# Residual and output hand-offs in both stages start from a primed semaphore count, and a wait on the context-transpose path is dropped

A Trainium2 kernel in raw Bass, reviewed for correctness before it was run.

## The reference

~~~python
import numpy as np
import jax
import jax.numpy as jnp
def _softmax(x, axis=-1):
    return jax.nn.softmax(x, axis=axis)
def _gelu(x):
    return jax.nn.gelu(x, approximate=True)
def _silu(x):
    return jax.nn.silu(x)
def _sigmoid(x):
    return jax.nn.sigmoid(x)
def _layernorm(x, axis=-1, eps=1e-05):
    m = jnp.mean(x, axis=axis, keepdims=True)
    v = jnp.var(x, axis=axis, keepdims=True)
    return (x - m) / jnp.sqrt(v + eps)
def _scatter_add(tgt, idx, src, axis=0):
    return tgt.at[idx].add(src)
def _segment_sum(src, seg, n):
    return jax.ops.segment_sum(src, seg, n)
kernel_name = 'mk_sandwich_d1_jaxref_r4_d12b7d'
def setup_inputs(seed: int=0):
    np.random.seed(seed)
    _w = jnp.asarray
    def _L0_attn_setup():
        import jax, jax.numpy as jnp
        import numpy as np
        import math
        N_HEADS = 16
        DIM = 256
        B, S = (2, 512)
        def _split_heads(x, n_heads):
            b, s, d = x.shape
            dh = d // n_heads
            return x.reshape(b, s, n_heads, dh).transpose(0, 2, 1, 3)
        key = jax.random.key(seed)
        ks = jax.random.split(key, 9)
        std = 0.02
        inp = {'query': jax.random.normal(ks[0], (B, S, DIM), dtype=jnp.float32), 'mask': jnp.ones((B, S), dtype=jnp.int64), 'q_w': jax.random.normal(ks[1], (DIM, DIM), dtype=jnp.float32) * std, 'q_b': jnp.zeros((DIM,), dtype=jnp.float32), 'k_w': jax.random.normal(ks[2], (DIM, DIM), dtype=jnp.float32) * std, 'k_b': jnp.zeros((DIM,), dtype=jnp.float32), 'v_w': jax.random.normal(ks[3], (DIM, DIM), dtype=jnp.float32) * std, 'v_b': jnp.zeros((DIM,), dtype=jnp.float32), 'out_w': jax.random.normal(ks[4], (DIM, DIM), dtype=jnp.float32) * std, 'out_b': jnp.zeros((DIM,), dtype=jnp.float32)}
        return inp
    _L0_attn_in = _L0_attn_setup()
    def _L0_ffn_setup():
        import jax, jax.numpy as jnp
        import numpy as np
        B, L, D = (4, 256, 256)
        E, H, K = (16, 128, 8)
        EPS = 1e-12
        def _l2norm(v, axis=-1):
            n = jnp.sqrt(jnp.sum(v * v, axis=axis, keepdims=True))
            return v / jnp.maximum(n, EPS)
        if __name__ == '__main__':
            out = reference(**setup_inputs())
            print(out.shape)
        key = jax.random.key(seed)
        ks = jax.random.split(key, 8)
        s = lambda fan_in: 1.0 / np.sqrt(fan_in)
        return {'x': jax.random.normal(ks[0], (B, L, D), jnp.float32), 'gate_w': jax.random.normal(ks[1], (E, D), jnp.float32) * s(D), 'w_gate': jax.random.normal(ks[2], (E, D, H), jnp.float32) * s(D), 'w_up': jax.random.normal(ks[3], (E, D, H), jnp.float32) * s(D), 'w_down': jax.random.normal(ks[4], (E, H, D), jnp.float32) * s(H), 'sw_gate': jax.random.normal(ks[5], (D, H), jnp.float32) * s(D), 'sw_up': jax.random.normal(ks[6], (D, H), jnp.float32) * s(D), 'sw_down': jax.random.normal(ks[7], (H, D), jnp.float32) * s(H)}
    _L0_ffn_in = _L0_ffn_setup()
    _d = {'L0_attn_query': _L0_attn_in['query'], 'L0_attn_mask': _L0_attn_in['mask'], 'L0_attn_q_w': _L0_attn_in['q_w'], 'L0_attn_q_b': _L0_attn_in['q_b'], 'L0_attn_k_w': _L0_attn_in['k_w'], 'L0_attn_k_b': _L0_attn_in['k_b'], 'L0_attn_v_w': _L0_attn_in['v_w'], 'L0_attn_v_b': _L0_attn_in['v_b'], 'L0_attn_out_w': _L0_attn_in['out_w'], 'L0_attn_out_b': _L0_attn_in['out_b'], 'L0_ffn_gate_w': _L0_ffn_in['gate_w'], 'L0_ffn_w_gate': _L0_ffn_in['w_gate'], 'L0_ffn_w_up': _L0_ffn_in['w_up'], 'L0_ffn_w_down': _L0_ffn_in['w_down'], 'L0_ffn_sw_gate': _L0_ffn_in['sw_gate'], 'L0_ffn_sw_up': _L0_ffn_in['sw_up'], 'L0_ffn_sw_down': _L0_ffn_in['sw_down']}
    _x0 = _d['L0_attn_query']
    _d['L0_attn_query'] = jax.random.normal(jax.random.fold_in(jax.random.key(seed), 1), (8, 1024, 256), dtype=_x0.dtype)
    del _x0
    return _d
def reference(L0_attn_query, L0_attn_mask, L0_attn_q_w, L0_attn_q_b, L0_attn_k_w, L0_attn_k_b, L0_attn_v_w, L0_attn_v_b, L0_attn_out_w, L0_attn_out_b, L0_ffn_gate_w, L0_ffn_w_gate, L0_ffn_w_up, L0_ffn_w_down, L0_ffn_sw_gate, L0_ffn_sw_up, L0_ffn_sw_down):
    def _L0_attn_ref(query, mask, q_w, q_b, k_w, k_b, v_w, v_b, out_w, out_b):
        import jax, jax.numpy as jnp
        import numpy as np
        import math
        N_HEADS = 16
        DIM = 256
        B, S = (2, 512)
        def _split_heads(x, n_heads):
            b, s, d = x.shape
            dh = d // n_heads
            return x.reshape(b, s, n_heads, dh).transpose(0, 2, 1, 3)
        b, s, d = query.shape
        h = N_HEADS
        dh = d // h
        scale = math.sqrt(dh)
        q = _split_heads(query @ q_w.T + q_b, h) / scale
        k = _split_heads(query @ k_w.T + k_b, h)
        v = _split_heads(query @ v_w.T + v_b, h)
        scores = jnp.einsum('bhqd,bhkd->bhqk', q, k)
        attn = jax.nn.softmax(scores.astype(jnp.float32), axis=-1).astype(query.dtype)
        ctx = jnp.einsum('bhqk,bhkd->bhqd', attn, v)
        ctx = ctx.transpose(0, 2, 1, 3).reshape(b, s, d)
        out = ctx @ out_w.T + out_b
        return out
    def _L0_ffn_ref(x, gate_w, w_gate, w_up, w_down, sw_gate, sw_up, sw_down):
        import jax, jax.numpy as jnp
        import numpy as np
        B, L, D = (4, 256, 256)
        E, H, K = (16, 128, 8)
        EPS = 1e-12
        def _l2norm(v, axis=-1):
            n = jnp.sqrt(jnp.sum(v * v, axis=axis, keepdims=True))
            return v / jnp.maximum(n, EPS)
        if __name__ == '__main__':
            out = reference(**setup_inputs())
            print(out.shape)
        b, l, d = x.shape
        xf = x.reshape(-1, d)
        logits = _l2norm(xf) @ _l2norm(gate_w).T
        scores = jax.nn.sigmoid(logits)
        topk_scores, topk_idx = jax.lax.top_k(scores, K)
        topk_w = topk_scores / jnp.sum(topk_scores, axis=-1, keepdims=True)
        combine = jnp.sum(jax.nn.one_hot(topk_idx, E, dtype=xf.dtype) * topk_w[..., None], axis=1)
        g = jnp.einsum('nd,edh->neh', xf, w_gate)
        u = jnp.einsum('nd,edh->neh', xf, w_up)
        y = jnp.einsum('neh,ehd->ned', jax.nn.silu(g) * u, w_down)
        routed = jnp.einsum('ned,ne->nd', y, combine)
        shared = jax.nn.silu(xf @ sw_gate) * (xf @ sw_up) @ sw_down
        return (routed + shared).reshape(b, l, d)
    x = L0_attn_query
    x = x + _layernorm(_L0_attn_ref(_layernorm(x, axis=-1), L0_attn_mask, L0_attn_q_w, L0_attn_q_b, L0_attn_k_w, L0_attn_k_b, L0_attn_v_w, L0_attn_v_b, L0_attn_out_w, L0_attn_out_b), axis=-1)
    x = x + _layernorm(_L0_ffn_ref(_layernorm(x, axis=-1), L0_ffn_gate_w, L0_ffn_w_gate, L0_ffn_w_up, L0_ffn_w_down, L0_ffn_sw_gate, L0_ffn_sw_up, L0_ffn_sw_down), axis=-1)
    return x
_drawn_inputs = setup_inputs
def setup_inputs(seed=0):
    import zlib
    import numpy as np
    out = dict(_drawn_inputs(seed))
    spreads = {'L0_attn_q_b': (0.0, 0.8),
     'L0_attn_k_b': (0.0, 0.8),
     'L0_attn_v_b': (0.0, 0.1),
     'L0_attn_out_b': (0.0, 0.1)}
    factors = {'L0_attn_q_w': 4.492, 'L0_attn_k_w': 4.438}
    for name, (base, spread) in spreads.items():
        noise = np.random.default_rng([zlib.crc32(name.encode()), seed]).standard_normal(out[name].shape)
        drawn = base * np.exp(spread * noise) if base else spread * noise
        out[name] = jnp.asarray(drawn.astype(out[name].dtype))
    for name, factor in factors.items():
        out[name] = (out[name] * factor).astype(out[name].dtype)
    return out
~~~

## The kernel before

This version passed the check below.

Parts that the change does not touch are left out, as marked.

~~~python
import concourse.bass as bass
from concourse import mybir
from contextlib import ExitStack
BATCHES, SEQ, D = 8, 1024, 256
HEADS = 16
DH = D // HEADS
CH = 128
CHUNKS = SEQ // CH
HALF = SEQ // 2
HC = HALF // CH
KD = D // 128
QUADS = HEADS // 4
STEPS = 2 * QUADS
UNITS = STEPS * CHUNKS
VW = DH + 1
EXPERTS, HID, TOPK = 16, 128, 8
ALL_E = EXPERTS + 1
TOKENS = BATCHES * SEQ
GROUP = 512
GROUPS = TOKENS // GROUP
EPS = 1e-5
RSQRT_SEED = 0x5F3759DF
# ... lines 23 to 25 left out
ALU = mybir.AluOpType
ACT = mybir.ActivationFunctionType
AX_X = mybir.AxisListType.X
PARTS = [(0, 0), (1, 0), (0, 1)]
JOBS = {
# ... lines 31 to 41 left out
PER_BATCH = {"XT": 4, "QK": 8, "V": 4, "SH": 8, "OT": 8, "CT": 4, "OP": 4}
def wait_apart(engine, semaphore, value, passed):
    engine.wait_ge(semaphore, value)
    engine.sem_inc(passed, 1)
def attention_stage(nc, x, x1, wq, wk, wv, wo, biases, ob, ident_dram):
# ... lines 47 to 49 left out
    with ctx:
        def sb(name, shape, dt=F32):
            return ctx.enter_context(nc.sbuf_tensor(name, shape, dt))
        def pb(name, shape):
            return ctx.enter_context(nc.psum_tensor(name, shape, F32))
        def sem(name):
            return ctx.enter_context(nc.semaphore(name))
# ... lines 57 to 120 left out
        o_stored = sem("o_stored")
        job_ready = {k: sem(f"{k}_ready") for k in PER_BATCH}
        job_read = {k: sem(f"{k}_read") for k in PER_BATCH}
        job_hi = {k: sem(f"{k}_hi") for k in ("XT", "QK", "CT")}
        def nth(kind, B, i):
            return B * PER_BATCH[kind] + (i + 1)
        STACK_INC = 16 * 28
        block = ctx.enter_context(nc.Block())
        @block.sync
        def _(sp):
# ... lines 131 to 139 left out
            def load_stack(B, q, first):
                sp.wait_ge(job_read["QK"], nth("QK", B, 7))
                if not first:
                    sp.wait_ge(st_ready, 2 * (UNITS * (B - 1) + 16 * (q + 1)))
                for j in range(4):
# ... lines 145 to 147 left out
                    Q, K = q_stack[q][j // 2], k_stack[q][j // 2]
                    for dst, rows, part in ((Q, 0, compact["q"][0]), (Q, 16, compact["q"][1]), (Q, 48, compact["q"][0]),
                                            (K, 0, compact["k"][0]), (K, 16, compact["k"][0]), (K, 48, compact["k"][1])):
                        sp.dma_start(dst[base + rows:base + rows + DH, :].bitcast(F32),
                                     part[src, m, :].bitcast(F32)).then_inc(stack_loaded[q], 16)
                    sp.dma_start(Q[base + 32:base + 33, :].bitcast(F32),
                                 Q[base + 33:base + 34, :].bitcast(F32)).then_inc(stack_loaded[q], 16)
            def load_shift(B, s):
                q, f = (s // 2) % QUADS, s % 2
                sp.wait_ge(job_read["SH"], nth("SH", B, s))
                for j in range(4):
                    row = 64 * (j % 2) + 32
                    sp.dma_start(q_stack[q][j // 2][row:row + 1, f * HALF:(f + 1) * HALF].bitcast(F32),
                                 shift_row[f][HC * j:HC * (j + 1), :].bitcast(F32)).then_inc(shift_loaded, 16)
            def load_residual(B, f):
                if not (isinstance(B, int) and B == 0 and f == 0):
                    wait_apart(sp, x1_stored, 16 * (2 * B + f), passed["sp"])
                sp.dma_start(x_res[:, :, :], xv[:, bass.ds(B * CHUNKS + f * HC, HC), :]).then_inc(res_loaded, 16)
            def store_x1(B, f):
                wait_apart(sp, x1_ready, 2 * B + f + 1, passed["sp"])
                sp.dma_start(x1v[:, bass.ds(B * CHUNKS + f * HC, HC), :], x_res[:, :, :]).then_inc(x1_stored, 16)
            for q in range(3):
                sp.wait_ge(stacks_set, 5 * (q + 1))
                load_stack(0, q, True)
            load_shift(0, 0)
            def batch(b, first, last):
                if first:
                    sp.wait_ge(stacks_set, 5 * QUADS)
                load_stack(b, 3, first)
                if not first:
                    load_residual(b - 1, 0)
                if not last:
                    wait_apart(sp, job_ready["XT"], nth("XT", b, 3), passed["sp"])
                    load_x(b + 1)
                load_shift(b, 1)
                if not first:
                    store_x1(b - 1, 0)
# ... lines 185 to 192 left out
                    load_stack(b + 1, 0, False)
                    load_stack(b + 1, 1, False)
                load_shift(b, 6)
                load_shift(b, 7)
                if not last:
                    load_stack(b + 1, 2, False)
                    load_shift(b, 8)
            batch(0, True, False)
            with sp.Fori(1, BATCHES - 1) as b:
                batch(b, False, False)
            batch(BATCHES - 1, False, True)
            load_residual(BATCHES - 1, 0)
            store_x1(BATCHES - 1, 0)
            load_residual(BATCHES - 1, 1)
            store_x1(BATCHES - 1, 1)
            sp.wait_ge(x1_stored, 16 * 2 * BATCHES)
        @block.tensor
        def _(pe):
            mm = nc.tensor.matmul
            before = []
            def st(U, s, kc, new_step):
                q, f = s // 2, s % 2
                if new_step is not None:
                    pe.wait_ge(shift_loaded, 64 * (new_step + 1))
                for p in range(2):
                    if not (isinstance(U, int) and U == 0):
                        pe.wait_ge(exp_done, 2 * (U - 1) + p + 1)
                    for e in range(2):
                        rows = slice(64 * e, 64 * e + 64)
                        last = mm(st_bank[p][:, e, :], k_stack[q][p][rows, kc * CH:(kc + 1) * CH],
                                  q_stack[q][p][rows, f * HALF:(f + 1) * HALF], start=True, stop=True)
# ... lines 224 to 235 left out
            def pv(U, S, s, kc):
# ... lines 237 to 240 left out
                for j in range(4):
                    last = mm(o_bank[32 * j:32 * j + 32, :], v_quad[q][:, kc, VW * j:VW * j + 32],
                              probs[0 if kc % 2 == 0 else 1][:, j, :], start=(kc == 0), stop=(kc == CHUNKS - 1))
                last.then_inc(pv_done, 1)
            def job(kind, B, i):
                if before:
                    k0, B0, i0 = before.pop()
                    pe.wait_ge(job_read[k0], nth(k0, B0, i0))
                before.append((kind, B, i))
                if kind == "XT":
# ... lines 251 to 255 left out
                elif kind == "QK":
                    half, n, m = i // 4, "qk"[i // 2 % 2], i % 2
                    pe.wait_ge(job_read["XT"], nth("XT", B, 2 * half + 1))
                    steps = [(k, a, w) for k in range(KD) for a, w in PARTS]
                    for t, (k, a, w) in enumerate(steps):
                        last = mm(job_bank[:, :], w_parts[n][w][:, k, m * 128:(m + 1) * 128],
                                  xT[a][:, k, half * HALF:(half + 1) * HALF], start=(t == 0), stop=(t == len(steps) - 1))
                elif kind == "V":
                    pe.wait_ge(job_read["XT"], nth("XT", B, 3))
                    steps = [(k, a, w) for k in range(KD) for a, w in PARTS]
                    for c in (2 * i, 2 * i + 1):
# ... lines 267 to 269 left out
                elif kind == "SH":
                    pe.wait_ge(row_max_ready, nth("SH", B, i))
                    last = nc.tensor.transpose(job_bank[0:4 * HC, 0:CH], row_max[:, :], ident[:, :])
                elif kind == "OT":
                    pe.wait_ge(o_stored, nth("OT", B, i))
                    for c in range(HC):
                        last = nc.tensor.transpose(job_bank[:, c * CH:(c + 1) * CH], o_sb[:, c * CH:(c + 1) * CH], ident[:, :])
                elif kind == "CT":
                    f, k = i // 2, i % 2
                    pe.wait_ge(job_read["OT"], nth("OT", B, 6 + f))
                    for c in range(HC):
                        last = nc.tensor.transpose(job_bank[:, c * CH:(c + 1) * CH],
                                                   ctx_tok[f][:, c, k * 128:(k + 1) * 128], ident[:, :])
                else:
                    f, h = i // 2, i % 2
                    pe.wait_ge(job_read["CT"], nth("CT", B, 2 * f + 1))
                    steps = [(k, a, w) for k in range(KD) for a, w in PARTS]
                    for c in (2 * h, 2 * h + 1):
                        for t, (k, a, w) in enumerate(steps):
                            last = mm(job_bank[:, (c % 2) * D:(c % 2 + 1) * D], cT[a][:, k, c * CH:(c + 1) * CH],
                                      w_parts["o"][w][:, k, :], start=(t == 0), stop=(t == len(steps) - 1))
                last.then_inc(job_ready[kind], 1)
            pe.wait_ge(const_loaded, 16 * 8)
            for i in range(4):
# ... lines 294 to 307 left out
            def batch(b, first, last):
# ... lines 309 to 311 left out
                for u in range(UNITS):
                    s, kc = u // CHUNKS, u % CHUNKS
                    U, S = UNITS * b + u, STEPS * b + s
# ... lines 315 to 327 left out
                    if u in JOBS:
                        kind, off, i = JOBS[u]
                        if not (off == -1 and first or off == 1 and last or last and kind == "SH" and i == STEPS):
                            job(kind, b + off, i)
                    if maxima:
# ... lines 333 to 340 left out
            for i in range(2):
                job("OP", BATCHES - 1, i)
            for i in range(2, 4):
                job("CT", BATCHES - 1, i)
            for i in range(2, 4):
                job("OP", BATCHES - 1, i)
        @block.scalar
        def _(act):
            def job(kind, B, i):
                act.wait_ge(job_ready[kind], nth(kind, B, i))
                if kind == "XT":
                    half, k = i // 2, i % 2
                    if not (isinstance(B, int) and B == 0):
                        act.wait_ge(job_ready["V"], nth("V", B - 1, 3))
                    nc.scalar.activation(xT[0][:, k, half * HALF:(half + 1) * HALF], job_bank[:, :],
                                         ACT.Identity).then_inc(job_hi["XT"], 1)
                elif kind == "QK":
                    half, n, m = i // 4, i // 2 % 2, i % 2
                    if i == 0 and not (isinstance(B, int) and B == 0):
                        act.wait_ge(stack_loaded[3], STACK_INC * B)
                    nc.scalar.activation(compact["qk"[n]][0][:, m, half * HALF:(half + 1) * HALF], job_bank[:, :],
                                         ACT.Identity, bias=bias[:, n, m:m + 1]).then_inc(job_hi["QK"], 1)
                elif kind == "V":
                    if i == 0 and not (isinstance(B, int) and B == 0):
                        act.wait_ge(v_copied, QUADS * B)
                    nc.scalar.activation(v_stage[:, 2 * i:2 * i + 2, :, 0:DH],
                                         job_bank[:, :].rearrange("p (c h d) -> p c h d", c=2, h=HEADS),
                                         ACT.Copy).then_inc(job_read["V"], 1)
                elif kind == "CT":
                    k = i % 2
                    if i >= 2 or not (isinstance(B, int) and B == 0):
                        act.wait_ge(job_ready["OP"], nth("OP", B, 1) if i >= 2 else nth("OP", B - 1, 3))
                    nc.scalar.activation(cT[0][:, k, :], job_bank[:, :], ACT.Identity,
                                         bias=bias[:, 2, k:k + 1]).then_inc(job_hi["CT"], 1)
            act.wait_ge(weights_split, 9)
            act.wait_ge(bias_set, 2)
            act.wait_ge(ones_set, 1)
            for i in range(4):
                job("XT", 0, i)
            for i in range(8):
                job("QK", 0, i)
            for i in range(4):
                job("V", 0, i)
            def store_o(S):
                act.wait_ge(pv_done, CHUNKS * S)
                if not (isinstance(S, int) and S == 1):
                    act.wait_ge(job_ready["OT"], S - 1)
                nc.scalar.activation(o_sb[:, :], o_bank[:, :], ACT.Copy).then_inc(o_stored, 1)
            def batch(b, first, last):
                for u in range(UNITS):
                    s, kc = u // CHUNKS, u % CHUNKS
                    U, S = UNITS * b + u, STEPS * b + s
# ... lines 393 to 400 left out
                    if u - 1 in JOBS:
                        kind, off, i = JOBS[u - 1]
                        if kind in ("XT", "QK", "V", "CT") and not (off == -1 and first or off == 1 and last):
                            job(kind, b + off, i)
            batch(0, True, False)
# ... lines 406 to 412 left out
        def _(dve):
            v = nc.vector
            LN_X = CHUNKS + 12
            LN_A = HC + 12
# ... lines 417 to 437 left out
            def ln_x_aggr(B, c):
                wait_apart(dve, ln_x_chain, LN_X * B + c + 1, passed["dve"])
                v.bn_aggr(mv_x[:, c, :], stats[:, c, :]).then_inc(mean_x_ready, 1)
            def ln_x_rstd(B, n):
# ... lines 442 to 444 left out
            def ln_a_stats(B, i):
                f, h = i // 2, i % 2
                H = 2 * B + f
                for c in (2 * h, 2 * h + 1):
                    v.bn_stats(stats_a[:, c, :], attn_out[:, c, :]).then_inc(ln_a_chain, 1)
                for c in (2 * h, 2 * h + 1):
                    wait_apart(dve, ln_a_chain, LN_A * H + c + 1, passed["dve"])
                    v.bn_aggr(mv_a[:, c, :], stats_a[:, c, :]).then_inc(mean_a_ready, 1)
            def ln_a_rstd(B, f, n):
                H = 2 * B + f
# ... lines 455 to 465 left out
            def combine_maxima(S, f):
                dve.wait_ge(smax_read, 32 * (S + 1))
                if not (isinstance(S, int) and S == 0):
                    dve.wait_ge(job_ready["SH"], S)
                v.tensor_tensor(row_max[:, :], score_max[f][:, :, 0], score_max[f][:, :, 1],
                                ALU.max).then_inc(row_max_ready, 1)
            def job(kind, B, i):
                if kind in ("XT", "QK", "CT"):
                    dve.wait_ge(job_hi[kind], nth(kind, B, i))
                    if kind == "XT":
                        half, k = i // 2, i % 2
                        at = (slice(None), k, slice(half * HALF, (half + 1) * HALF))
                        v.tensor_tensor(xT[1][at], job_bank[:, :], xT[0][at].bitcast(F32),
                                        ALU.subtract).then_inc(job_read[kind], 1)
                    else:
                        if kind == "QK":
                            half, n, m = i // 4, i // 2 % 2, i % 2
                            at = (slice(None), m, slice(half * HALF, (half + 1) * HALF))
                            hi, lo, col = compact["qk"[n]][0][at], compact["qk"[n]][1][at], bias[:, n, m:m + 1]
                        else:
                            k = i % 2
                            hi, lo, col = cT[0][:, k, :], cT[1][:, k, :], bias[:, 2, k:k + 1]
# ... lines 488 to 490 left out
                if kind == "V":
                    return
                dve.wait_ge(job_ready[kind], nth(kind, B, i))
                if kind == "SH":
                    f = i % 2
                    S = STEPS * B + i
                    if not (isinstance(S, int) and S < 2):
                        dve.wait_ge(shift_loaded, 64 * (S - 1))
                    v.tensor_scalar(shift_row[f][:, :], job_bank[0:4 * HC, 0:CH], -1.0, None,
                                    ALU.mult).then_inc(job_read["SH"], 1)
                elif kind == "OT":
                    q, f = i // 2, i % 2
                    S = STEPS * B + i
                    o4 = job_bank[:, :].rearrange("p (c j w) -> p c j w", c=HC, j=4)
                    v.reciprocal(recip[:, :, :, :], o4[:, :, :, DH:DH + 1]).then_inc(recip_ready, 1)
                    if q == 0 and not (isinstance(B, int) and B == 0):
                        dve.wait_ge(job_ready["CT"], nth("CT", B - 1, 2 * f + 1))
                    dve.wait_ge(recip_ready, S + 1)
                    v.tensor_tensor(ctx_tok[f][:, :, 64 * q:64 * q + 64].rearrange("p c (j w) -> p c j w", j=4),
                                    o4[:, :, :, 0:DH], recip[:, :, :, :].to_broadcast([128, HC, 4, DH]),
                                    ALU.mult).then_inc(job_read["OT"], 1)
                else:
                    f, h = i // 2, i % 2
                    if h == 0 and not (isinstance(B, int) and B == 0 and f == 0):
                        dve.wait_ge(x1_ready, 2 * B + f)
                    v.tensor_tensor(attn_out[:, 2 * h:2 * h + 2, :], job_bank[:, :].rearrange("p (c d) -> p c d", c=2),
                                    out_bias[:, :, :], ALU.add).then_inc(job_read["OP"], 1)
                    dve.wait_ge(job_read["OP"], nth("OP", B, i))
                    ln_a_stats(B, i)
            v.memset(v_stage[:, :, :, :], 1.0).then_inc(ones_set, 1)
            for c in range(CHUNKS):
                ln_x_stats(0, c)
            for c in range(CHUNKS):
                ln_x_aggr(0, c)
            for n in range(12):
                ln_x_rstd(0, n)
            dve.wait_ge(const_loaded, 16 * 8)
            v.tensor_scalar(scaled[:, :, :], w_raw["q"], DH ** -0.5, None, ALU.mult).then_inc(weights_split, 1)
            v.tensor_scalar(bias[:, 0, :], bias_raw[:, 0, :], DH ** -0.5, None, ALU.mult).then_inc(bias_set, 1)
            v.tensor_copy(bias[:, 1:3, :], bias_raw[:, 1:3, :]).then_inc(bias_set, 1)
# ... lines 531 to 550 left out
            def batch(b, first, last):
                for u in range(UNITS):
                    s, kc = u // CHUNKS, u % CHUNKS
                    S = STEPS * b + s
                    maxima = s + 2 < STEPS or not last
                    if kc == 0 and not (last and s == STEPS - 1):
                        combine_maxima(S + 1, (s + 1) % 2)
                    if u - 1 in JOBS:
                        kind, off, i = JOBS[u - 1]
                        if not (off == -1 and first or off == 1 and last or last and kind == "SH" and i == STEPS):
                            job(kind, b + off, i)
                    if maxima:
# ... lines 563 to 570 left out
                    if not last and 1 <= u <= 8:
                        ln_x_aggr(b + 1, u - 1)
                    if not first and (6 <= u <= 8 or 12 <= u <= 14):
                        for n in range(2, 4):
                            ln_a_rstd(b - 1, int(u >= 12), 4 * ((u - 6) % 6) + n)
# ... lines 576 to 583 left out
            for f in range(2):
                job("CT", BATCHES - 1, 2 * f)
                job("CT", BATCHES - 1, 2 * f + 1)
                job("OP", BATCHES - 1, 2 * f)
                job("OP", BATCHES - 1, 2 * f + 1)
                for n in range(12):
                    ln_a_rstd(BATCHES - 1, f, n)
        @block.gpsimd
        def _(pool):
# ... lines 593 to 598 left out
            def norm_x(B):
                wait_apart(pool, ln_x_chain, (CHUNKS + 12) * (B + 1), passed["pool"])
                for c in range(CHUNKS):
                    g.tensor_scalar(x_in[:, c, :], x_in[:, c, :], mv_x[:, c, 0:1], rstd_x[:, c:c + 1],
                                    ALU.subtract, ALU.mult).then_inc(x_normed, 1)
            def copy_v(B, q, first):
                wait_apart(pool, job_read["V"], nth("V", B, 3), passed["pool"])
                if not first:
                    wait_apart(pool, pv_done, UNITS * (B - 1) + 16 * (q + 1), passed["pool"])
                g.tensor_copy(v_quad[q][:, :, 0:4 * VW].rearrange("p c (h w) -> p c h w", h=4),
                              v_stage[:, :, 4 * q:4 * q + 4, :]).then_inc(v_copied, 1)
            def residual(B, f):
                H = 2 * B + f
                wait_apart(pool, ln_a_chain, (HC + 12) * (H + 1), passed["pool"])
                for c in range(HC):
                    g.tensor_scalar(attn_out[:, c, :], attn_out[:, c, :], mv_a[:, c, 0:1], rstd_a[:, c:c + 1],
                                    ALU.subtract, ALU.mult).then_inc(pool_chain, 1)
                wait_apart(pool, res_loaded, 16 * (H + 1), passed["pool"])
                wait_apart(pool, pool_chain, HC * (H + 1), passed["pool"])
                g.tensor_tensor(x_res[:, :, :], attn_out[:, :, :], x_res[:, :, :], ALU.add).then_inc(x1_ready, 1)
            set_stacks(0)
            norm_x(0)
            for q in range(1, QUADS):
                set_stacks(q)
            wait_apart(pool, stacks_set, 5 * QUADS, passed["pool"])
            for q in range(3):
                copy_v(0, q, True)
            def batch(b, first, last):
                copy_v(b, 3, first)
                if not first:
                    residual(b - 1, 0)
                if not last:
                    norm_x(b + 1)
                if not first:
                    residual(b - 1, 1)
                if not last:
                    for q in range(3):
                        copy_v(b + 1, q, False)
            batch(0, True, False)
            with pool.Fori(1, BATCHES - 1) as b:
                batch(b, False, False)
            batch(BATCHES - 1, False, True)
            residual(BATCHES - 1, 0)
            residual(BATCHES - 1, 1)
def expert_stage(nc, x1, out, comb_dram, gate_w, w_gate, w_up, w_down, sw_gate, sw_up, sw_down, ident_dram):
    x1v = x1.rearrange("(n p) d -> p n d", p=CH)
    outv = out.rearrange("(n p) d -> p n d", p=CH)
    GC = GROUP // CH
    WC = 3 * D
    ctx = ExitStack()
    with ctx:
        def sb(name, shape, dt=F32):
            return ctx.enter_context(nc.sbuf_tensor(name, shape, dt))
        def pb(name, shape):
            return ctx.enter_context(nc.psum_tensor(name, shape, F32))
        def sem(name):
            return ctx.enter_context(nc.semaphore(name))
# ... lines 656 to 692 left out
        names = """f_const_loaded w_hi_ready w_split gate_ready gate_chain gate_sq_ready gT_ready gT_hi gT_read
            f_x_loaded f_x_normed ln_chain f_mean_ready xT_ready xT_hi_ready xT_read sq_ready norm_chain
            lg_ready lg_read tanh_ready route_chain cbT_ready cbT_read comb_stored
            gu_ready silu_done gated_done h_done h_hi_done h_ready down_done y_stored y_chain y_mean_ready
            y_normed f_res_loaded out_ready out_stored""".split()
        S = {n: sem(n) for n in names}
        w_loaded = [sem(f"w_loaded{i}") for i in range(2)]
        cb_loaded = [sem(f"cb_loaded{i}") for i in range(4)]
        passed = {e: sem(f"f_passed_{e}") for e in ("dve", "pool", "sp")}
        block = ctx.enter_context(nc.Block())
        INTERLEAVE = 4
        LN = GC + 12
        ROUTE = 1 + 2 * GC + 4
        @block.sync
        def _(sp):
            def load_w(e):
                if e >= 2:
                    sp.wait_ge(S["w_split"], e - 1)
                if e < EXPERTS:
                    parts = (w_gate[e], w_up[e], w_down[e])
                else:
                    parts = (sw_gate, sw_up, sw_down)
                r = w_raw[e % 2]
# ... lines 716 to 719 left out
                sp.dma_start(r[:, 2 * D:3 * D], parts[2]).then_inc(w_loaded[e % 2], 16)
            def load_x(g):
                sp.dma_start(x_in[:, :, :], x1v[:, bass.ds(g * GC, GC), :]).then_inc(S["f_x_loaded"], 16)
            def store_comb(g):
                wait_apart(sp, S["cbT_read"], g + 1, passed["sp"])
                sp.dma_start(comb_dram[:, bass.ds(g * GROUP, GROUP)], combT[:, :]).then_inc(S["comb_stored"], 16)
            def load_cb(g, e):
                if e == 0:
                    wait_apart(sp, S["comb_stored"], 16 * (g + 1), passed["sp"])
                n = EXPERTS * g + e
                if not (isinstance(n, int) and n < 4):
                    wait_apart(sp, S["h_done"], n - 3, passed["sp"])
                sp.dma_start(cb[e % 4][:, :],
                             comb_dram[e, bass.ds(g * GROUP, GROUP)].partition_broadcast(128)).then_inc(cb_loaded[e % 4], 16)
            def load_res(g):
                if not (isinstance(g, int) and g == 0):
                    wait_apart(sp, S["out_stored"], 16 * g, passed["sp"])
                sp.dma_start(x_res[:, :, :], x1v[:, bass.ds(g * GC, GC), :]).then_inc(S["f_res_loaded"], 16)
            def store_out(g):
                wait_apart(sp, S["out_ready"], g + 1, passed["sp"])
                sp.dma_start(outv[:, bass.ds(g * GC, GC), :], x_res[:, :, :]).then_inc(S["out_stored"], 16)
            load_x(0)
            sp.dma_start(ident[:, :], ident_dram).then_inc(S["f_const_loaded"], 16)
            sp.dma_start(gate_raw[:, :], gate_w).then_inc(S["f_const_loaded"], 16)
            for e in range(INTERLEAVE):
                load_w(e)
            sp.wait_ge(S["xT_ready"], KD)
            load_x(1)
            store_comb(0)
            def group(g, first, last):
                for e in range(EXPERTS):
                    load_cb(g, e)
                    if first and e + INTERLEAVE < ALL_E:
                        load_w(e + INTERLEAVE)
                    if e == 1 and not first:
                        load_res(g - 1)
                    if e == 8 and not last:
                        wait_apart(sp, S["xT_ready"], KD * (g + 2), passed["sp"])
                        if isinstance(g, int):
                            if g + 2 < GROUPS:
                                load_x(g + 2)
                        else:
                            load_x(g + 2)
                    if e == 12 and not first:
                        store_out(g - 1)
                if not last:
                    store_comb(g + 1)
            group(0, True, False)
            with sp.Fori(1, GROUPS - 3, 2) as g:
                group(g, False, False)
                group(g + 1, False, False)
            group(GROUPS - 3, False, False)
            group(GROUPS - 2, False, False)
            group(GROUPS - 1, False, True)
            load_res(GROUPS - 1)
            store_out(GROUPS - 1)
            sp.wait_ge(S["out_stored"], 16 * GROUPS)
        @block.tensor
        def _(pe):
            mm = nc.tensor.matmul
            before = []
            READ = {"XT": "xT_read", "LG": "lg_read", "CB": "cbT_read", "GT": "gT_read"}
            NTH = {"XT": KD, "LG": 1, "CB": 1, "GT": KD}
            def take_bank(kind, g, i):
                if before:
                    k0, g0, i0 = before.pop()
                    pe.wait_ge(S[READ[k0]], NTH[k0] * g0 + i0 + 1)
                before.append((kind, g, i))
            def xt(g, par, k):
                take_bank("XT", g, k)
                pe.wait_ge(S["f_x_normed"], GC * (g + 1))
                for c in range(GC):
# ... lines 792 to 866 left out
            with pe.Fori(1, GROUPS - 3, 2) as g:
                group(g, 1, False, False)
                group(g + 1, 0, False, False)
            group(GROUPS - 3, 1, False, False)
            group(GROUPS - 2, 0, False, False)
            group(GROUPS - 1, 1, False, True)
        @block.scalar
        def _(act):
# ... lines 875 to 900 left out
                    act.wait_ge(S["gated_done"], n - 1)
                i = (e + par) % 2
                a_(gate_act[i][:, :], g_bank[i][:, :], ACT.Silu).then_inc(S["silu_done"], 1)
            def h_hi(g, par, e):
                n = ALL_E * g + e
                if e < EXPERTS:
                    act.wait_ge(S["h_done"], EXPERTS * g + e + 1)
                else:
                    act.wait_ge(S["gated_done"], n + 1)
                if not (isinstance(n, int) and n < 2):
                    act.wait_ge(S["down_done"], n - 1)
                i = (e + par) % 2
                a_(h[i][0][:, :], h32[i][:, :], ACT.Copy).then_inc(S["h_hi_done"], 1)
            def store_y(g):
                act.wait_ge(S["down_done"], ALL_E * (g + 1))
                if not (isinstance(g, int) and g == 0):
                    act.wait_ge(S["out_ready"], g)
                for i in range(2):
                    a_(y[:, 2 * i:2 * i + 2, :], y_bank[:, 2 * i:2 * i + 2, :], ACT.Copy).then_inc(S["y_stored"], 1)
            act.wait_ge(S["f_const_loaded"], 32)
            a_(gate_sq[:, :], gate_raw[:, :], ACT.Square, accum_out=gate_n[:, 0:1]).then_inc(S["gate_sq_ready"], 1)
            for c in range(GC):
                squares(0, c)
            for k in range(KD):
                act.wait_ge(S["gT_ready"], k + 1)
                a_(gT[0][:, k, :], job_bank[:, 0:EXPERTS], ACT.Identity).then_inc(S["gT_hi"], 1)
            for k in range(KD):
                xt_hi(0, 0, k)
            for e in range(INTERLEAVE):
                split_hi(e)
            tanh(0)
            def group(g, par, first, last):
# ... lines 933 to 950 left out
            group(0, 0, True, False)
            with act.Fori(1, GROUPS - 3, 2) as g:
                group(g, 1, False, False)
                group(g + 1, 0, False, False)
            group(GROUPS - 3, 1, False, False)
            group(GROUPS - 2, 0, False, False)
            group(GROUPS - 1, 1, False, True)
            h_hi(GROUPS - 1, 1, ALL_E - 1)
            store_y(GROUPS - 1)
        @block.vector
        def _(dve):
# ... lines 962 to 981 left out
            def ln_stats(g, first_group):
# ... lines 983 to 987 left out
                for c in range(GC):
                    wait_apart(dve, S["ln_chain"], LN * g + c + 1, passed["dve"])
                    v.bn_aggr(mv[:, c, :], stats[:, c, :]).then_inc(S["f_mean_ready"], 1)
            def ln_rstd(g, n):
# ... lines 992 to 1013 left out
            def route_step(g, n):
# ... lines 1015 to 1017 left out
                if n:
                    wait_apart(dve, chain, base + n, passed["dve"])
                if n == 0:
                    ins = v.tensor_scalar(scores[:, :, :], scores[:, :, :], 0.5, 0.5, ALU.mult, ALU.add)
# ... lines 1022 to 1064 left out
            def y_stats(g):
# ... lines 1066 to 1068 left out
                for c in range(GC):
                    wait_apart(dve, S["y_chain"], LN * g + c + 1, passed["dve"])
                    v.bn_aggr(mv_y[:, c, :], stats_y[:, c, :]).then_inc(S["y_mean_ready"], 1)
            def y_rstd(g, n):
# ... lines 1073 to 1132 left out
            group(0, 0, True, False)
            with dve.Fori(1, GROUPS - 3, 2) as g:
                group(g, 1, False, False)
                group(g + 1, 0, False, False)
            group(GROUPS - 3, 1, False, False)
            group(GROUPS - 2, 0, False, False)
            group(GROUPS - 1, 1, False, True)
            h_lo(GROUPS - 1, 1, ALL_E - 1)
            y_stats(GROUPS - 1)
            for n in range(12):
                y_rstd(GROUPS - 1, n)
        @block.gpsimd
        def _(pool):
            gp = nc.gpsimd
            def norm_x(g):
                wait_apart(pool, S["ln_chain"], LN * (g + 1), passed["pool"])
                for c in range(GC):
                    gp.tensor_scalar(x_in[:, c, :], x_in[:, c, :], mv[:, c, 0:1], rstd[:, c:c + 1],
                                     ALU.subtract, ALU.mult).then_inc(S["f_x_normed"], 1)
            def finish(g):
                wait_apart(pool, S["y_chain"], LN * (g + 1), passed["pool"])
                for c in range(GC):
                    gp.tensor_scalar(y[:, c, :], y[:, c, :], mv_y[:, c, 0:1], rstd_y[:, c:c + 1],
                                     ALU.subtract, ALU.mult).then_inc(S["y_normed"], 1)
                wait_apart(pool, S["f_res_loaded"], 16 * (g + 1), passed["pool"])
                wait_apart(pool, S["y_normed"], GC * (g + 1), passed["pool"])
                gp.tensor_tensor(x_res[:, :, :], y[:, :, :], x_res[:, :, :], ALU.add).then_inc(S["out_ready"], 1)
            norm_x(0)
            def group(g, first, last):
                if not last:
                    norm_x(g + 1)
                if not first:
                    finish(g - 1)
            group(0, True, False)
            with pool.Fori(1, GROUPS - 1) as g:
                group(g, False, False)
            group(GROUPS - 1, False, True)
            finish(GROUPS - 1)
def kernel(**inputs):
    import numpy as np
    import concourse.bacc as bacc
    from concourse.bass_utils import run_bass_kernel_spmd
    nc = bacc.Bacc("TRN2", target_bir_lowering=False, num_devices=1)
# ... lines 1176 to 1186 left out
    t = {n: nc.dram_tensor(f"in_{n}", v.shape, mybir.dt.from_np(v.dtype), kind="ExternalInput").ap() for n, v in laid.items()}
    out = nc.dram_tensor("out", (TOKENS, D), F32, kind="ExternalOutput").ap()
    x1 = nc.dram_tensor("x1", (TOKENS, D), F32).ap()
    comb_dram = nc.dram_tensor("comb_dram", (EXPERTS, TOKENS), F32).ap()
# ... lines 1191 to 1196 left out
~~~

## The change

The change gives the attention stage's `x1_stored` and `x1_ready`, and the expert stage's `out_stored` and `out_ready`, one starting credit each. The first use of a buffer then waits like every later use, and the special cases for batch 0 and group 0 disappear. Every threshold on these four semaphores moves up by one step to match. The ScalarE wait before the rewrite of `cT[0]` is removed because the single job bank already orders that write after the matmuls that read the old contents.

~~~diff
--- before.py
+++ after.py
@@ -159,14 +159,14 @@
                     row = 64 * (j % 2) + 32
                     sp.dma_start(q_stack[q][j // 2][row:row + 1, f * HALF:(f + 1) * HALF].bitcast(F32),
                                  shift_row[f][HC * j:HC * (j + 1), :].bitcast(F32)).then_inc(shift_loaded, 16)
             def load_residual(B, f):
-                if not (isinstance(B, int) and B == 0 and f == 0):
-                    wait_apart(sp, x1_stored, 16 * (2 * B + f), passed["sp"])
+                wait_apart(sp, x1_stored, 16 * (2 * B + f + 1), passed["sp"])
                 sp.dma_start(x_res[:, :, :], xv[:, bass.ds(B * CHUNKS + f * HC, HC), :]).then_inc(res_loaded, 16)
             def store_x1(B, f):
-                wait_apart(sp, x1_ready, 2 * B + f + 1, passed["sp"])
+                wait_apart(sp, x1_ready, 2 * B + f + 2, passed["sp"])
                 sp.dma_start(x1v[:, bass.ds(B * CHUNKS + f * HC, HC), :], x_res[:, :, :]).then_inc(x1_stored, 16)
+            sp.sem_inc(x1_stored, 16)
             for q in range(3):
                 sp.wait_ge(stacks_set, 5 * (q + 1))
                 load_stack(0, q, True)
             load_shift(0, 0)
@@ -204,9 +204,9 @@
             load_residual(BATCHES - 1, 0)
             store_x1(BATCHES - 1, 0)
             load_residual(BATCHES - 1, 1)
             store_x1(BATCHES - 1, 1)
-            sp.wait_ge(x1_stored, 16 * 2 * BATCHES)
+            sp.wait_ge(x1_stored, 16 * (2 * BATCHES + 1))
         @block.tensor
         def _(pe):
             mm = nc.tensor.matmul
             before = []
@@ -367,10 +367,8 @@
                                          job_bank[:, :].rearrange("p (c h d) -> p c h d", c=2, h=HEADS),
                                          ACT.Copy).then_inc(job_read["V"], 1)
                 elif kind == "CT":
                     k = i % 2
-                    if i >= 2 or not (isinstance(B, int) and B == 0):
-                        act.wait_ge(job_ready["OP"], nth("OP", B, 1) if i >= 2 else nth("OP", B - 1, 3))
                     nc.scalar.activation(cT[0][:, k, :], job_bank[:, :], ACT.Identity,
                                          bias=bias[:, 2, k:k + 1]).then_inc(job_hi["CT"], 1)
             act.wait_ge(weights_split, 9)
             act.wait_ge(bias_set, 2)
@@ -510,10 +508,10 @@
                                     o4[:, :, :, 0:DH], recip[:, :, :, :].to_broadcast([128, HC, 4, DH]),
                                     ALU.mult).then_inc(job_read["OT"], 1)
                 else:
                     f, h = i // 2, i % 2
-                    if h == 0 and not (isinstance(B, int) and B == 0 and f == 0):
-                        dve.wait_ge(x1_ready, 2 * B + f)
+                    if h == 0:
+                        dve.wait_ge(x1_ready, 2 * B + f + 1)
                     v.tensor_tensor(attn_out[:, 2 * h:2 * h + 2, :], job_bank[:, :].rearrange("p (c d) -> p c d", c=2),
                                     out_bias[:, :, :], ALU.add).then_inc(job_read["OP"], 1)
                     dve.wait_ge(job_read["OP"], nth("OP", B, i))
                     ln_a_stats(B, i)
@@ -615,8 +613,9 @@
                                     ALU.subtract, ALU.mult).then_inc(pool_chain, 1)
                 wait_apart(pool, res_loaded, 16 * (H + 1), passed["pool"])
                 wait_apart(pool, pool_chain, HC * (H + 1), passed["pool"])
                 g.tensor_tensor(x_res[:, :, :], attn_out[:, :, :], x_res[:, :, :], ALU.add).then_inc(x1_ready, 1)
+            pool.sem_inc(x1_ready, 1)
             set_stacks(0)
             norm_x(0)
             for q in range(1, QUADS):
                 set_stacks(q)
@@ -731,14 +730,14 @@
                     wait_apart(sp, S["h_done"], n - 3, passed["sp"])
                 sp.dma_start(cb[e % 4][:, :],
                              comb_dram[e, bass.ds(g * GROUP, GROUP)].partition_broadcast(128)).then_inc(cb_loaded[e % 4], 16)
             def load_res(g):
-                if not (isinstance(g, int) and g == 0):
-                    wait_apart(sp, S["out_stored"], 16 * g, passed["sp"])
+                wait_apart(sp, S["out_stored"], 16 * (g + 1), passed["sp"])
                 sp.dma_start(x_res[:, :, :], x1v[:, bass.ds(g * GC, GC), :]).then_inc(S["f_res_loaded"], 16)
             def store_out(g):
-                wait_apart(sp, S["out_ready"], g + 1, passed["sp"])
+                wait_apart(sp, S["out_ready"], g + 2, passed["sp"])
                 sp.dma_start(outv[:, bass.ds(g * GC, GC), :], x_res[:, :, :]).then_inc(S["out_stored"], 16)
+            sp.sem_inc(S["out_stored"], 16)
             load_x(0)
             sp.dma_start(ident[:, :], ident_dram).then_inc(S["f_const_loaded"], 16)
             sp.dma_start(gate_raw[:, :], gate_w).then_inc(S["f_const_loaded"], 16)
             for e in range(INTERLEAVE):
@@ -772,9 +771,9 @@
             group(GROUPS - 2, False, False)
             group(GROUPS - 1, False, True)
             load_res(GROUPS - 1)
             store_out(GROUPS - 1)
-            sp.wait_ge(S["out_stored"], 16 * GROUPS)
+            sp.wait_ge(S["out_stored"], 16 * (GROUPS + 1))
         @block.tensor
         def _(pe):
             mm = nc.tensor.matmul
             before = []
@@ -912,10 +911,9 @@
                 i = (e + par) % 2
                 a_(h[i][0][:, :], h32[i][:, :], ACT.Copy).then_inc(S["h_hi_done"], 1)
             def store_y(g):
                 act.wait_ge(S["down_done"], ALL_E * (g + 1))
-                if not (isinstance(g, int) and g == 0):
-                    act.wait_ge(S["out_ready"], g)
+                act.wait_ge(S["out_ready"], g + 1)
                 for i in range(2):
                     a_(y[:, 2 * i:2 * i + 2, :], y_bank[:, 2 * i:2 * i + 2, :], ACT.Copy).then_inc(S["y_stored"], 1)
             act.wait_ge(S["f_const_loaded"], 32)
             a_(gate_sq[:, :], gate_raw[:, :], ACT.Square, accum_out=gate_n[:, 0:1]).then_inc(S["gate_sq_ready"], 1)
@@ -1156,8 +1154,9 @@
                                      ALU.subtract, ALU.mult).then_inc(S["y_normed"], 1)
                 wait_apart(pool, S["f_res_loaded"], 16 * (g + 1), passed["pool"])
                 wait_apart(pool, S["y_normed"], GC * (g + 1), passed["pool"])
                 gp.tensor_tensor(x_res[:, :, :], y[:, :, :], x_res[:, :, :], ALU.add).then_inc(S["out_ready"], 1)
+            pool.sem_inc(S["out_ready"], 1)
             norm_x(0)
             def group(g, first, last):
                 if not last:
                     norm_x(g + 1)
~~~

## The check

The check is the build for the chip, then a run in the instruction-level simulator with its race detector on. The run must end, and the outputs must be finite and agree with the reference within bounds. The ways it can end:

A. it passes
B. a data race: two accesses to the same memory (SBUF, PSUM or DRAM) that nothing orders, a PSUM bank conflict among them
C. a semaphore race: a wait that different increments can meet, or an increment or clear that is not ordered with a wait and can change what the wait sees
D. deadlock or hang: instructions wait on each other for ever, whether the build finds the cycle, the simulator stops, or the run times out
E. NaN or inf turns up in an output or on the way
F. wrong values: finite, but they differ from the reference by more than the check allows
G. a read of memory that was never written or still holds another tile's data, or an access out of bounds
H. the build refuses the kernel: no space, an operand or instruction that the hardware rules do not allow, or a check of the builder such as low-precision accumulation
I. the chip stops the program with an error

## The review, before the run

**cT[0] without its wait (the largest removal).** ScalarE writes `cT[0][:, k, :]`, and the OP matmuls on TensorE read `cT[a]`. The deleted wait asked for OP(B,1) before CT(B,2), and for OP(B-1,3) before CT(B,0). What remains is `act.wait_ge(job_ready[kind], nth(kind, B, i))`, so the question is whether CT ready implies that the earlier OP is done.

- On TensorE every job first runs `pe.wait_ge(job_read[k0], nth(k0, B0, i0))` for the job before it.
- `job_read["OP"]` is raised by the VectorE add, which follows its wait on `job_ready["OP"]`. That in turn is raised by the last OP matmul.
- If those OP jobs came before the CT job in TensorE order, the chain is OP matmul, `job_ready["OP"]`, VectorE, `job_read["OP"]`, TensorE, CT transpose, `job_ready["CT"]`, ScalarE.
- `JOBS` is hidden, but the old kernel proves the order. Had OP(B,1) come after CT(B,2), TensorE would have waited for `job_read["CT"]`, which needed ScalarE, which needed OP(B,1). That version ran to the end. The visible tail also has OP 0–1, CT 2–3, OP 2–3.
- The VectorE write of `cT[1]` follows `job_hi["CT"]` and inherits the same chain.

The Trainium skill's TensorE page also says matmuls complete in program order. The removed wait was redundant.

**x1_ready.** It holds 1 from `pool.sem_inc(x1_ready, 1)` plus one per residual, so residual H brings it to H+2.
- `store_x1` waits `2 * B + f + 2`, which is H+2: exactly residual H.
- The OP job waits `2 * B + f + 1`, which is H+1: residual H-1, or the credit alone at H=0.
- This wait also protects `mv_a` and `rstd_a`, which VectorE rewrites only after it.
- Residual 0 depends on VectorE statistics that follow the wait for 1, so no tensor increment can stand in for the credit.

**x1_stored.** The credit is 16 and each store adds 16.
- `load_residual` waits `16 * (2 * B + f + 1)`: 16 at H=0, 32 at H=1, which is store 0.
- Only one store is in flight. Store H needs residual H, which needs load H, which waited for store H-1.
- The first wait precedes the first store in SP order, so DMA completions cannot mix with the credit.
- There are 16 stores: 16 + 256 = 272 = `16 * (2 * BATCHES + 1)`. The expert stage therefore still reads a finished `x1`.

**out_ready and out_stored.** GROUPS is 16.
- `store_y(g)` needs g+1: the credit plus finishes 0 to g-1.
- `store_out(g)` needs g+2: finish g.
- `load_res(g)` needs `16 * (g + 1)`: the credit plus g stores.
- The last wait is 16·17 = 272, and the supply is 16 + 256.
- `load_res(0)` precedes `store_out(0)`. `finish(0)` depends on `store_y(0)` through the `y` statistics, so the credit is always consumed first.

**Loops.** In the SP loop `b` runs 1 to 6. At b=1 the residual waits are for 16 and 32, and the stores wait for 2 and 3. The peeled last batch and the two trailing stores continue the same H sequence. The expert loops step by two, Pool's by one, but these expressions depend on g alone, so they are unaffected.

**Deadlock.** Each credit is raised at the start of its engine's stream with no wait in front of it. No first waiter can block the engine that supplies its credit.

**Hidden lines.** An unshifted wait on one of the four semaphores would be one step early. The visible waits already cover every buffer they guard (`x_res`, `attn_out`, `mv_a`, `rstd_a`, `y`, `mv_y`, `rstd_y`), so none is expected.

**Least trusted place.** `sp.sem_inc(x1_stored, 16)` and its `out_stored` twin put a sequencer increment on a DMA semaphore. The skill's DMA page advises a dedicated semaphore that is 0 at first DMA use and waits in multiples of 16. The multiples hold, but the zero start does not. The page gives this as advice and names no build check. `sem_inc` itself already builds in `wait_apart`, although with 1.

**Shapes, dtypes and numerics.** No operand or arithmetic instruction changes.

Chances: A 0.86, B 0.04, C 0.04, D 0.02, E 0.003, F 0.007, G 0.005, H 0.02, I 0.005.

Forecast: A

## The result

The version passed the check.

## Which parts matter

Each of these was run through the same check:

- the change without its part at lines 163 to 169 (from `if not (isinstance(B, int) and B == 0 and f == 0):`) of the kernel before: failed with a data race ("RaceCondition: Single-core race (core 0) / READ(x_res) without proper synchronization with prior op WRITE(x_res) that updates res_loaded to 32, but this READ only waited on res_loaded >= 16. The prior op is SDMA packets on HWDGE queue of SP (qSPDynamicHW) engines 0,1,2,3,4,5,6,7,8,9,10,11,12,13,14,15 (#277 on engine 0). / Prior Instruction I-416 :  SP DMACopy out=[dt.float32@x_res_set:[[1024, 128], [256, 4], [1, 256]], R64[SP_bcreg0_lo:SP_bcreg0_hi]] in=[dt.float32@in_x_set:R[SP_tmp_414][[256, 128], [32768, 4], [1, 256]], R64[SP_bcreg0_lo:SP_bcreg0_hi]] ")
- the change without its part at lines 208 to 372 (from `sp.wait_ge(x1_stored, 16 * 2 * BATCHES)`) of the kernel before: passed the check
- the change without its part at lines 619 to 741 (from `set_stacks(0)`) of the kernel before: deadlocked ("DeadlockException: Deadlock detected! / simulate(): machine quiescent with 8 timeline(s) still parked — deadlock: /   core 0 I-11383: parked on SemWait { wait: SyncWait { sync_type: semaphore, id: 112, ant_name: Some("ln_a_chain"), wait_mode: sem_ge_reg, wait_value: None, wait_reg: Some("Pool_tmp_11380") }, receive_overhead_ns: 8 }")

## Why

**x_res in the attention stage.** One buffer goes through load H, residual H, store H, load H+1, with H = 2B+f. Pool orders residual H after load H with `wait_apart(pool, res_loaded, 16 * (H + 1), passed["pool"])`. Residual H brings `x1_ready` to H+2, because `pool.sem_inc(x1_ready, 1)` supplies one in advance. `store_x1` waits for `2 * B + f + 2`, which is exactly residual H. Store H brings `x1_stored` to 16(H+2), and load H+1 waits for that same number.

The run without the part at lines 163 to 169 shows the cost of a mismatch. It kept Pool's credit but restored the store's old threshold of H+1. Store 0 was then released by the credit alone, and each later store H by the credit plus the residuals up to H-1. The detector reported a read of `x_res` that had waited for `res_loaded >= 16` while a load took it to 32.

The printed text does not name the reader. Residual 0 fits, if an early store 0 let load 1 through. This follows from the same early threshold. The final wait for 272 could not have been met in that run either, since 16 stores give 256, but the race came first.

**The credit on x1_ready.** In VectorE's OP job, `dve.wait_ge(x1_ready, 2 * B + f + 1)` stands before the add into `attn_out` and before `ln_a_stats`, which starts the statistics counted by `ln_a_chain`. In Pool's `residual`, the wait for `(HC + 12) * (H + 1)` on `ln_a_chain`, 16 at H=0, stands before the add that raises `x1_ready`.

Without the credit, VectorE waits at H=0 for Pool's first residual, and Pool waits for VectorE's first statistics. The run without the part at lines 619 to 741 deadlocked, with a register-valued wait on `ln_a_chain` parked. In the printed code that is Pool's wait in `residual`, first reached inside the loop.

**cT[0].** The removed wait was implied by TensorE's order. Each job waits for `job_read` of the job before it, and `job_read["OP"]` follows the OP matmuls. The kernel before fixes the order of the hidden `JOBS`. Had OP(B,1) come after CT(B,2), TensorE would have waited for a read of CT(B,2) that needed ScalarE, and ScalarE waited for OP(B,1). That version passed, so OP comes first. The changed version passes without the wait.

**The last wait on x1_stored.** The run without the part at lines 208 to 372 kept the threshold 256 and the CT wait, and it passed. With the credit, 256 is the credit plus 15 stores, and load 15 had already waited for that number. The last store was therefore not awaited by that line. The check does not depend on the raised threshold. What else orders the last store before the expert stage is not shown.

**Expert stage.** The same counts hold: `store_out(g)` waits for g+2, `load_res(g)` for 16(g+1), `store_y(g)` for g+1, and the end for 16 + 16·16 = 272. The third run also reverted `load_res` and `store_out`, but it stopped in the attention stage and says nothing about them. Leaving out each expert part alone was not run.

## On a chip

The credit of 16 on `x1_stored` and `out_stored` means that these semaphores are not 0 when a DMA first uses them, while the Trainium skill's DMA page says that a DMA's dedicated semaphore must be 0 at first DMA use. The code keeps to multiples of 16 and the simulator passed it, but whether the nonzero start matters on a chip was not run. It is also open whether anything holds the last store of `x1` when the final wait is one step short.

## The review in hindsight

The forecast was right. The deciding step was counting supply against threshold at H=0 and at the end for all four semaphores. The remark that "Residual 0 depends on VectorE statistics that follow the wait for 1, so no tensor increment can stand in for the credit" describes the same cycle that deadlocked when the credit was left out. Using the earlier version's termination to recover the hidden order of OP and CT was also sound.

One step was right, and a run adds to it: "There are 16 stores: 16 + 256 = 272 = `16 * (2 * BATCHES + 1)`. The expert stage therefore still reads a finished `x1`." The arithmetic is right. The run that kept the old 256 also passed, so the check does not need that threshold to be raised.

## What to carry to other kernels

When a semaphore gets a starting credit, recount every waiter on every engine: a waiter left at its old threshold is released one step early, which here gave a data race in one run and went unnoticed by the check in another. On a semaphore that a DMA increments, weigh the credit against the DMA page's advice that it be 0 at first DMA use, which the check did not enforce on these two SP semaphores. A raised first wait without its credit can close a cycle with the engine that would later raise it, which here gave a deadlock. Before dropping a wait, find the chain that already implies it. A left-out part that still passes shows only that the check does not need that part.
